# Deeper transpose lead, single-copy bias with broadcast, and a reworked prologue (load order, warm-up, setup PSUM placement)

A Trainium2 kernel in raw Bass, reviewed for correctness before it was run.

## The reference

~~~python
import numpy as np
import jax
import jax.numpy as jnp
def _softmax(x, axis=-1):
    return jax.nn.softmax(x, axis=axis)
def _gelu(x):
    return jax.nn.gelu(x, approximate=True)
def _silu(x):
    return jax.nn.silu(x)
def _sigmoid(x):
    return jax.nn.sigmoid(x)
def _layernorm(x, axis=-1, eps=1e-05):
    m = jnp.mean(x, axis=axis, keepdims=True)
    v = jnp.var(x, axis=axis, keepdims=True)
    return (x - m) / jnp.sqrt(v + eps)
def _scatter_add(tgt, idx, src, axis=0):
    return tgt.at[idx].add(src)
def _segment_sum(src, seg, n):
    return jax.ops.segment_sum(src, seg, n)
kernel_name = 'mk_cond_resid_d1_seqx_r2_babfcd'
def setup_inputs(seed: int=0):
    np.random.seed(seed)
    _w = jnp.asarray
    def _rec_inputs():
        import jax
        import jax.numpy as jnp
        _rk = jax.random.key(seed)
        x = 4.136e-05 + 0.9999 * jax.random.normal(jax.random.fold_in(_rk, 1), (128, 128, 512), jnp.float32)
        _lenS = 128 - jax.random.randint(jax.random.fold_in(_rk, 7), (128,), 0, max(1, 128 // 4) + 1, jnp.int32)
        _lenS2 = 128 - jax.random.randint(jax.random.fold_in(_rk, 8), (128,), 0, max(1, 128 // 4) + 1, jnp.int32)
        cond_1024 = -0.00499425 + 1.0058 * jax.random.normal(jax.random.fold_in(_rk, 11), (128, 512), jnp.float32)
        return (x, cond_1024)
    x, cond_1024 = _rec_inputs()
    def _L0_cond_setup():
        import jax, jax.numpy as jnp
        import numpy as np
        B, N, D, C = (32, 128, 512, 512)
        key = jax.random.key(seed)
        k1, k2, k3, k4 = jax.random.split(key, 4)
        scale = 1.0 / np.sqrt(D)
        return {'encoded_utterance': jax.random.normal(k1, (B, D), dtype=jnp.float32), 'element_embeddings': jax.random.normal(k2, (B, N, D), dtype=jnp.float32), 'weight_matrix': jax.random.normal(k3, (2 * D, C), dtype=jnp.float32) * scale, 'W_proj': jax.random.normal(k4, (D, D), dtype=jnp.float32) * scale, 'b_proj': jnp.zeros((D,), dtype=jnp.float32)}
    _L0_cond_all = _L0_cond_setup()
    _L0_cond_in = {k: v for k, v in _L0_cond_all.items() if k in ('weight_matrix', 'W_proj', 'b_proj')}
    del _L0_cond_all
    return {'x': x, 'cond_1024': cond_1024, 'L0_cond_weight_matrix': _L0_cond_in['weight_matrix'], 'L0_cond_W_proj': _L0_cond_in['W_proj'], 'L0_cond_b_proj': _L0_cond_in['b_proj']}
def reference(x, cond_1024, L0_cond_weight_matrix, L0_cond_W_proj, L0_cond_b_proj):
    import jax
    import jax.numpy as jnp
    def _L0_cond_ref(encoded_utterance, element_embeddings, weight_matrix, W_proj, b_proj):
        import jax, jax.numpy as jnp
        import numpy as np
        B, N, D, C = (32, 128, 512, 512)
        u = jax.nn.gelu(encoded_utterance @ W_proj + b_proj, approximate=False)
        W_u, W_e = (weight_matrix[:D], weight_matrix[D:])
        logits = (u @ W_u)[:, None, :] + jnp.einsum('bnd,dc->bnc', element_embeddings, W_e)
        return logits
    x = x + _L0_cond_ref(cond_1024, x, L0_cond_weight_matrix, L0_cond_W_proj, L0_cond_b_proj)
    return x
_drawn_inputs = setup_inputs
def setup_inputs(seed=0):
    import zlib
    import numpy as np
    out = dict(_drawn_inputs(seed))
    spreads = {'L0_cond_b_proj': (0.0, 0.1)}
    factors = {}
    for name, (base, spread) in spreads.items():
        noise = np.random.default_rng([zlib.crc32(name.encode()), seed]).standard_normal(out[name].shape)
        drawn = base * np.exp(spread * noise) if base else spread * noise
        out[name] = jnp.asarray(drawn.astype(out[name].dtype))
    for name, factor in factors.items():
        out[name] = (out[name] * factor).astype(out[name].dtype)
    return out
~~~

## The kernel before

This version passed the check below.

~~~python
from contextlib import ExitStack
import concourse.bass as bass
from concourse import mybir
F32 = mybir.dt.float32
F32R = mybir.dt.float32r
BF16 = mybir.dt.bfloat16
ALU = mybir.AluOpType
ACT = mybir.ActivationFunctionType
P = 128
Q = 32
NQ = P // Q
TILES_PER_CHUNK = 2
CHUNKS_PER_GROUP = 4
N_RAW = 2
N_SPLIT = 4
N_BANKS = 4
N_STORE = 4
LEAD = 3
DIRECT = 2
WARM_UP = (5, 2)
def build_cond_residual(nc, x, cond, weight_matrix, w_proj, b_proj, out):
    B, N, D = x.shape
    C = weight_matrix.shape[1]
    assert B == P and D == C == 4 * P
    NJ = D // P
    NM = B // Q
    T = TILES_PER_CHUNK
    G = CHUNKS_PER_GROUP * T
    TILE = NM * P
    CHUNKS = N // T
    PER_TURN = N_RAW * CHUNKS_PER_GROUP
    TURNS = CHUNKS // PER_TURN
    assert T == 2 and PER_TURN % N_SPLIT == 0 and PER_TURN == 2 * N_STORE and N_BANKS == N_SPLIT
    assert DIRECT == 2 and N_BANKS >= DIRECT + 2
    w_u_dram = weight_matrix[0:D, :].rearrange("(p j) c -> p j c", j=NJ)
    w_e_dram = weight_matrix[D:2 * D, :].rearrange("(p j) c -> p j c", j=NJ)
    w_proj_dram = w_proj.rearrange("(p j) c -> p j c", j=NJ)
    b_proj_dram = b_proj.rearrange("(p j) -> p j", j=NJ)
    x_dram = x.rearrange("(i m) n (q w) -> q i m n w", m=NM, q=NQ)
    with ExitStack() as ctx:
        def sb(name, shape, dt=F32):
            return ctx.enter_context(nc.sbuf_tensor(name, shape, dt))
        def sem(name):
            return ctx.enter_context(nc.semaphore(name))
        x_raw = [sb(f"x_raw{s}", [P, G * TILE]) for s in range(N_RAW)]
        x_t = [sb(f"x_t{s}", [P, T, NJ, B]) for s in range(N_SPLIT)]
        x_hi = [sb(f"x_hi{s}", [P, T, NJ, B], F32R) for s in range(N_SPLIT)]
        x_lo = [sb(f"x_lo{s}", [P, T, NJ, B], F32R) for s in range(N_SPLIT)]
        y = [sb(f"y{s}", [P, 2 * T, C]) for s in range(N_STORE)]
        w_e = sb("w_e", [P, NJ, C])
        w_hi = sb("w_hi", [P, NJ, C], F32R)
        w_lo = sb("w_lo", [P, NJ, C], F32R)
        w_proj_sb = sb("w_proj_sb", [P, NJ, C])
        w_u = sb("w_u", [P, NJ, C])
        b_proj_sb = sb("b_proj_sb", [P, NJ])
        cond_sb = sb("cond_sb", [B, D])
        cond_t = sb("cond_t", [P, NJ, B])
        u_t = sb("u_t", [P, NJ, B])
        bias = sb("bias", [P, T, C])
        ident = sb("ident", [P, P])
        zeros = sb("zeros", [P, C], BF16)
        scratch = sb("scratch", [P, 1])
        banks = [ctx.enter_context(nc.psum_tensor(f"banks{s}", [P, T, C], F32)) for s in range(N_BANKS)]
        direct_psum = [banks[DIRECT][:, t, :].rearrange("p (j b) -> p j b", j=NJ) for t in range(T)]
        cond_psum = banks[N_BANKS - 1][:, 0, :].rearrange("p (j b) -> p j b", j=NJ)
        h_psum = banks[N_BANKS - 1][:, 1, :].rearrange("p (e b) -> p e b", e=NJ)
        bias_psum = banks[N_BANKS - 1][:, 0, :]
        cond_loaded = sem("cond_loaded")
        w_proj_loaded = sem("w_proj_loaded")
        b_proj_loaded = sem("b_proj_loaded")
        w_e_loaded = [sem(f"w_e_loaded{j}") for j in range(NJ)]
        w_u_loaded = sem("w_u_loaded")
        direct_loaded = [sem(f"direct_loaded{n}") for n in range(3)]
        first_blocks_loaded = [sem(f"first_blocks_loaded{n}") for n in range(2)]
        x_loaded = [sem(f"x_loaded{s}") for s in range(N_RAW)]
        zeros_ready = sem("zeros_ready")
        scratch_written = sem("scratch_written")
        ident_zeroed = sem("ident_zeroed")
        ident_ready = sem("ident_ready")
        cond_flipped = sem("cond_flipped")
        cond_ready = sem("cond_ready")
        h_ready = sem("h_ready")
        u_ready = sem("u_ready")
        bias_summed = sem("bias_summed")
        bias_ready = sem("bias_ready")
        w_diag_ready = sem("w_diag_ready")
        w_hi_ready = [sem(f"w_hi_ready{j}") for j in range(NJ)]
        w_lo_ready = [sem(f"w_lo_ready{j}") for j in range(NJ)]
        direct_flipped = sem("direct_flipped")
        direct_hi_ready = sem("direct_hi_ready")
        direct_lo_ready = sem("direct_lo_ready")
        turned = sem("turned")
        hi_ready = sem("hi_ready")
        lo_ready = sem("lo_ready")
        multiplied = sem("multiplied")
        last_multiplied = sem("last_multiplied")
        evacuated = sem("evacuated")
        last_evacuated = sem("last_evacuated")
        stored = [sem(f"stored{s}") for s in range(N_STORE)]
        last_stored = sem("last_stored")
        block = ctx.enter_context(nc.Block())
        LOADS = NQ * 16
        def raw_block(slot, tile, count):
            return x_raw[slot][:, tile * TILE:(tile + count) * TILE].rearrange(
                "p (m n w) -> p m n w", m=NM, n=count)
        direct = x_raw[0][:, 0:DIRECT * T * TILE].rearrange("p (n d) -> p n d", n=DIRECT * T)
        @block.sync
        def _(sp):
            def load_x(slot, n, tile, count, loaded):
                for q in range(NQ):
                    sp.dma_start(raw_block(slot, tile, count)[Q * q:Q * (q + 1)],
                                 x_dram[q, :, :, bass.ds(n, count), :]).then_inc(loaded, 16)
            def store(slot, n):
                sp.dma_start(out[:, bass.ds(n, 2 * T), :], y[slot][:, :, :]).then_inc(stored[slot], 16)
            def load_direct(n, tile, count):
                sp.dma_start(direct[:, tile:tile + count, :], x[:, tile:tile + count, :]).then_inc(direct_loaded[n], 16)
            def load_w_e(j):
                sp.dma_start(w_e[:, j, :], w_e_dram[:, j, :]).then_inc(w_e_loaded[j], 16)
            load_direct(0, 0, 1)
            load_w_e(0)
            load_direct(1, 1, 1)
            for j in range(1, NJ):
                load_w_e(j)
            load_direct(2, T, T)
            sp.dma_start(cond_sb[:, :], cond).then_inc(cond_loaded, 16)
            sp.dma_start(w_proj_sb[:, :, :], w_proj_dram).then_inc(w_proj_loaded, 16)
            sp.dma_start(b_proj_sb[:, :], b_proj_dram).then_inc(b_proj_loaded, 16)
            load_x(0, DIRECT * T, DIRECT * T, T, first_blocks_loaded[0])
            sp.dma_start(w_u[:, :, :], w_u_dram).then_inc(w_u_loaded, 16)
            load_x(0, (DIRECT + 1) * T, (DIRECT + 1) * T, T, first_blocks_loaded[1])
            load_x(1, G, 0, G, x_loaded[1])
            def turn(it, first, last):
                for s in range(N_RAW):
                    chunk = it * PER_TURN + s * CHUNKS_PER_GROUP
                    if not last:
                        sp.wait_ge(turned, chunk + CHUNKS_PER_GROUP - DIRECT)
                        if first and s == 0:
                            sp.wait_ge(direct_flipped, DIRECT * T)
                        load_x(s, (chunk + PER_TURN) * T, 0, G, x_loaded[s])
                    if not (first and s == 0):
                        sp.wait_ge(evacuated, chunk)
                        store((2 * s - 1) % N_STORE, (chunk - 2) * T)
                    sp.wait_ge(evacuated, chunk + 2)
                    store(2 * s, chunk * T)
            turn(0, True, False)
            with sp.Fori(1, TURNS - 1) as it:
                turn(it, False, False)
            turn(TURNS - 1, False, True)
            sp.wait_ge(evacuated, CHUNKS - 1)
            sp.dma_start(out[:, N - 2 * T:N - T, :], y[N_STORE - 1][:, 0:T, :]).then_inc(last_stored, 16)
            for t in range(T):
                sp.wait_ge(last_evacuated, t + 1)
                sp.dma_start(out[:, N - T + t, :], y[N_STORE - 1][:, T + t, :]).then_inc(last_stored, 16)
            for s in range(N_STORE - 1):
                sp.wait_ge(stored[s], 16 * TURNS)
            sp.wait_ge(stored[N_STORE - 1], 16 * (TURNS - 1))
            sp.wait_ge(last_stored, 16 * (T + 1))
        @block.gpsimd
        def _(pool):
            pool.memset(ident[:, :], 0.0).then_inc(ident_zeroed, 1)
            pool.wait_ge(ident_zeroed, 1)
            pool.affine_select(out=ident[:, :], in_=ident[:, :], compare_op=ALU.not_equal, fill=1.0,
                               base=0, pattern=[[-1, P]], channel_multiplier=1).then_inc(ident_ready, 1)
            pool.wait_ge(ident_ready, 1)
            for j in range(NJ):
                pool.wait_ge(w_e_loaded[j], 16)
                diag = w_e[:, j, :].rearrange("p (a r) -> p a r", r=NJ)[:, :, j]
                pool.tensor_tensor(diag, diag, ident[:, :], ALU.add).then_inc(w_diag_ready, 1)
            def lo(chunk, s, first):
                pool.wait_ge(hi_ready, chunk + 1 - DIRECT)
                if not first:
                    pool.wait_ge(multiplied, chunk - N_SPLIT + 1)
                pool.tensor_tensor(x_lo[s][:, :, :, :], x_t[s][:, :, :, :], x_hi[s][:, :, :, :].bitcast(F32),
                                   ALU.subtract).then_inc(lo_ready, 1)
            for c in range(DIRECT, N_SPLIT):
                lo(c, c, True)
            with pool.Fori(1, CHUNKS // N_SPLIT) as it:
                for s in range(N_SPLIT):
                    lo(it * N_SPLIT + s, s, False)
        @block.scalar
        def _(act):
            def direct_hi(n):
                act.wait_ge(direct_flipped, n + 1)
                act.copy(x_hi[n // T][:, n % T, :, :], direct_psum[n % T]).then_inc(direct_hi_ready, 1)
            act.wait_ge(zeros_ready, 1)
            act.copy(scratch[:, :], zeros[:, 0:1]).then_inc(scratch_written, 1)
            for n in range(T):
                direct_hi(n)
            for j in range(1, NJ):
                act.wait_ge(w_diag_ready, j + 1)
                act.copy(w_hi[:, j, :], w_e[:, j, :]).then_inc(w_hi_ready[j], 1)
            for n in range(T, DIRECT * T):
                direct_hi(n)
            def hi(chunk, s, first):
                act.wait_ge(turned, chunk + 1 - DIRECT)
                if not first:
                    act.wait_ge(multiplied, chunk - N_SPLIT + 1)
                act.copy(x_hi[s][:, :, :, :], x_t[s][:, :, :, :]).then_inc(hi_ready, 1)
            hi(2, 2, True)
            act.wait_ge(h_ready, 1)
            act.wait_ge(b_proj_loaded, 16)
            for e in range(NJ):
                last = act.activation(u_t[:, e, :], h_psum[:, e, :], ACT.Gelu, bias=b_proj_sb[:, e:e + 1])
            last.then_inc(u_ready, 1)
            for c in range(3, N_SPLIT):
                hi(c, c, True)
            with act.Fori(1, CHUNKS // N_SPLIT) as it:
                for s in range(N_SPLIT):
                    hi(it * N_SPLIT + s, s, False)
        @block.vector
        def _(dve):
            def transpose(out_, in_):
                return dve.transpose(out_.rearrange("p j (i m) -> p m j i", m=NM),
                                     in_.rearrange("p m (k j) -> p m j k", k=Q))
            def transpose_chunk(chunk, c, raw, first):
                if not first:
                    dve.wait_ge(lo_ready, chunk - N_SPLIT + 1 - DIRECT)
                for t in range(T):
                    last = transpose(x_t[c % N_SPLIT][:, t, :, :], raw[:, :, t, :])
                last.then_inc(turned, 1)
            def evacuate(it, c, first):
                dve.wait_ge(multiplied, it * PER_TURN + c + 1)
                if c % 2 == 0 and not first:
                    dve.wait_ge(stored[c // 2], 16 * it)
                dve.tensor_tensor(y[c // 2][:, c % 2 * T:(c % 2 + 1) * T, :], banks[c % N_BANKS][:, :, :],
                                  bias[:, :, :], ALU.add).then_inc(evacuated, 1)
            dve.memset(zeros[:, :], 0.0).then_inc(zeros_ready, 1)
            def direct_lo(n):
                dve.wait_ge(direct_hi_ready, n + 1)
                dve.tensor_tensor(x_lo[n // T][:, n % T, :, :], direct_psum[n % T],
                                  x_hi[n // T][:, n % T, :, :].bitcast(F32), ALU.subtract).then_inc(direct_lo_ready, 1)
            dve.wait_ge(w_diag_ready, 1)
            dve.tensor_copy(w_hi[:, 0, :], w_e[:, 0, :]).then_inc(w_hi_ready[0], 1)
            for n in range(T):
                direct_lo(n)
            for j in range(NJ):
                dve.wait_ge(w_hi_ready[j], 1)
                dve.tensor_tensor(w_lo[:, j, :], w_e[:, j, :], w_hi[:, j, :].bitcast(F32),
                                  ALU.subtract).then_inc(w_lo_ready[j], 1)
            for n in range(T, DIRECT * T):
                direct_lo(n)
            dve.wait_ge(cond_flipped, 1)
            dve.tensor_copy(cond_t[:, :, :], cond_psum).then_inc(cond_ready, 1)
            for c in range(DIRECT, N_SPLIT):
                dve.wait_ge(first_blocks_loaded[c - DIRECT], LOADS)
                transpose_chunk(c, c, raw_block(0, c * T, T), True)
            dve.wait_ge(bias_summed, 1)
            for t in range(T):
                dve.tensor_copy(bias[:, t, :], bias_psum).then_inc(bias_ready, 1)
            dve.wait_ge(bias_ready, T)
            def turn(it, first, last):
                for c in range(PER_TURN):
                    ahead = c + LEAD
                    if not (last and ahead >= PER_TURN) and not (first and ahead < N_SPLIT):
                        group, at = divmod(ahead % PER_TURN, CHUNKS_PER_GROUP)
                        if at == 0:
                            dve.wait_ge(x_loaded[group], (it + 1) * LOADS)
                        raw = raw_block(group, 0, G)[:, :, at * T:(at + 1) * T, :]
                        transpose_chunk(it * PER_TURN + ahead, ahead % PER_TURN, raw, first and ahead < N_SPLIT + DIRECT)
                    if not (last and c == PER_TURN - 1):
                        evacuate(it, c, first)
            turn(0, True, False)
            with dve.Fori(1, TURNS - 1) as it:
                turn(it, False, False)
            turn(TURNS - 1, False, True)
            for t in range(T):
                dve.wait_ge(last_multiplied, t + 1)
                dve.tensor_tensor(y[N_STORE - 1][:, T + t, :], banks[N_BANKS - 1][:, t, :], bias[:, t, :],
                                  ALU.add).then_inc(last_evacuated, 1)
        @block.tensor
        def _(pe):
            def warm_up(n):
                for _ in range(n):
                    pe.matmul(banks[N_BANKS - 1][:, 1, :], zeros[:, 0:P], zeros[:, :], start=True, stop=True)
            def flip(psum, rows, done):
                for j in range(NJ):
                    last = pe.transpose(psum[:, j, :], rows.rearrange("b (p j) -> b j p", j=NJ)[:, j, :], ident[:, :])
                last.then_inc(done, 1)
            pe.wait_ge(zeros_ready, 1)
            pe.wait_ge(ident_ready, 1)
            for t in range(T):
                warm_up(WARM_UP[t])
                pe.wait_ge(direct_loaded[t], 16)
                flip(direct_psum[t], direct[:, t, :], direct_flipped)
            def product(bank, a, b, j, first=False, last=False):
                return pe.matmul(bank, a[:, j, :], b[:, j, :], start=first, stop=last)
            for j in range(NJ + 1):
                if j < NJ:
                    pe.wait_ge(w_hi_ready[j], 1)
                    for t in range(T):
                        if j == 0:
                            pe.wait_ge(direct_hi_ready, t + 1)
                        product(banks[0][:, t, :], x_hi[0][:, t], w_hi, j, first=(j == 0))
                    for t in range(T):
                        if j == 0:
                            pe.wait_ge(direct_lo_ready, t + 1)
                        product(banks[0][:, t, :], x_lo[0][:, t], w_hi, j)
                if j > 0:
                    pe.wait_ge(w_lo_ready[j - 1], 1)
                    for t in range(T):
                        last = product(banks[0][:, t, :], x_hi[0][:, t], w_lo, j - 1, last=(j == NJ))
                if j == NJ - 2:
                    pe.wait_ge(direct_loaded[2], 16)
                    for t in range(T):
                        flip(direct_psum[t], direct[:, T + t, :], direct_flipped)
            last.then_inc(multiplied, 1)
            pe.wait_ge(cond_loaded, 16)
            flip(cond_psum, cond_sb[:, :], cond_flipped)
            def products(chunk, s, first, by_tile=False):
                if isinstance(chunk, int) and chunk < DIRECT:
                    pe.wait_ge(direct_lo_ready, DIRECT * T)
                else:
                    pe.wait_ge(lo_ready, chunk + 1 - DIRECT)
                if not first:
                    pe.wait_ge(evacuated, chunk - N_BANKS + 1)
                for t in range(T):
                    for j in range(NJ):
                        product(banks[s][:, t, :], x_hi[s][:, t], w_hi, j, first=(j == 0))
                        product(banks[s][:, t, :], x_hi[s][:, t], w_lo, j)
                        last = product(banks[s][:, t, :], x_lo[s][:, t], w_hi, j, last=(j == NJ - 1))
                    if by_tile:
                        last.then_inc(last_multiplied, 1)
                if not by_tile:
                    last.then_inc(multiplied, 1)
            products(1, 1, True)
            pe.wait_ge(cond_ready, 1)
            pe.wait_ge(w_proj_loaded, 16)
            w_proj_cols = w_proj_sb[:, :, :].rearrange("p j (d e) -> p j e d", e=NJ)
            for e in range(NJ):
                for j in range(NJ):
                    last = pe.matmul(h_psum[:, e, :], w_proj_cols[:, j, e, :], cond_t[:, j, :],
                                     start=(j == 0), stop=(j == NJ - 1))
            last.then_inc(h_ready, 1)
            products(2, 2, True)
            pe.wait_ge(u_ready, 1)
            pe.wait_ge(w_u_loaded, 16)
            for e in range(NJ):
                last = pe.matmul(bias_psum, u_t[:, e, :], w_u[:, e, :], start=(e == 0), stop=(e == NJ - 1))
            last.then_inc(bias_summed, 1)
            pe.wait_ge(bias_ready, T)
            products(3, 3, True)
            with pe.Fori(1, CHUNKS // N_SPLIT - 1) as it:
                for s in range(N_SPLIT):
                    products(it * N_SPLIT + s, s, False)
            for c in range(CHUNKS - N_SPLIT, CHUNKS):
                products(c, c % N_SPLIT, False, by_tile=(c == CHUNKS - 1))
_INS = ["x", "cond_1024", "L0_cond_weight_matrix", "L0_cond_W_proj", "L0_cond_b_proj"]
def kernel(**inputs):
    import numpy as np
    import concourse.bacc as bacc
    from concourse.bass_utils import run_bass_kernel_spmd
    nc = bacc.Bacc("TRN2", target_bir_lowering=False, num_devices=1)
    arrays, args = {}, []
    for name in _INS:
        a = np.ascontiguousarray(inputs[name])
        arrays[f"in_{name}"] = a
        args.append(nc.dram_tensor(f"in_{name}", a.shape, mybir.dt.from_np(a.dtype), kind="ExternalInput").ap())
    out = nc.dram_tensor("out", inputs["x"].shape, F32, kind="ExternalOutput").ap()
    build_cond_residual(nc, *args, out)
    result = run_bass_kernel_spmd(nc, [arrays], core_ids=[0])
    return result.results[0]["out"]
~~~

## The change

The change lets the vector engine transpose four chunks ahead of evacuation instead of three, so the split and multiply stages are fed earlier. The bias is kept once as `[P, C]` and broadcast over the two tiles of a chunk, which saves a copy in the prologue. The setup tensors trade places within the last PSUM pair so that chunk 3's first tile can start before the bias has been copied out. The first x tiles are loaded ahead of the weights, and the warm-up matmuls are redistributed to match.

~~~diff
--- before.py
+++ after.py
@@ -14,11 +14,11 @@
 N_RAW = 2
 N_SPLIT = 4
 N_BANKS = 4
 N_STORE = 4
-LEAD = 3
+LEAD = 4
 DIRECT = 2
-WARM_UP = (5, 2)
+WARM_UP = (5, 0, 1)
 def build_cond_residual(nc, x, cond, weight_matrix, w_proj, b_proj, out):
     B, N, D = x.shape
     C = weight_matrix.shape[1]
     assert B == P and D == C == 4 * P
@@ -55,17 +55,17 @@
         b_proj_sb = sb("b_proj_sb", [P, NJ])
         cond_sb = sb("cond_sb", [B, D])
         cond_t = sb("cond_t", [P, NJ, B])
         u_t = sb("u_t", [P, NJ, B])
-        bias = sb("bias", [P, T, C])
+        bias = sb("bias", [P, C])
         ident = sb("ident", [P, P])
         zeros = sb("zeros", [P, C], BF16)
         scratch = sb("scratch", [P, 1])
         banks = [ctx.enter_context(nc.psum_tensor(f"banks{s}", [P, T, C], F32)) for s in range(N_BANKS)]
         direct_psum = [banks[DIRECT][:, t, :].rearrange("p (j b) -> p j b", j=NJ) for t in range(T)]
-        cond_psum = banks[N_BANKS - 1][:, 0, :].rearrange("p (j b) -> p j b", j=NJ)
-        h_psum = banks[N_BANKS - 1][:, 1, :].rearrange("p (e b) -> p e b", e=NJ)
-        bias_psum = banks[N_BANKS - 1][:, 0, :]
+        cond_psum = banks[N_BANKS - 1][:, 1, :].rearrange("p (j b) -> p j b", j=NJ)
+        h_psum = banks[N_BANKS - 1][:, 0, :].rearrange("p (e b) -> p e b", e=NJ)
+        bias_psum = banks[N_BANKS - 1][:, 1, :]
         cond_loaded = sem("cond_loaded")
         w_proj_loaded = sem("w_proj_loaded")
         b_proj_loaded = sem("b_proj_loaded")
         w_e_loaded = [sem(f"w_e_loaded{j}") for j in range(NJ)]
@@ -116,11 +116,10 @@
                 sp.dma_start(direct[:, tile:tile + count, :], x[:, tile:tile + count, :]).then_inc(direct_loaded[n], 16)
             def load_w_e(j):
                 sp.dma_start(w_e[:, j, :], w_e_dram[:, j, :]).then_inc(w_e_loaded[j], 16)
             load_direct(0, 0, 1)
-            load_w_e(0)
             load_direct(1, 1, 1)
-            for j in range(1, NJ):
+            for j in range(NJ):
                 load_w_e(j)
             load_direct(2, T, T)
             sp.dma_start(cond_sb[:, :], cond).then_inc(cond_loaded, 16)
             sp.dma_start(w_proj_sb[:, :, :], w_proj_dram).then_inc(w_proj_loaded, 16)
@@ -222,9 +221,9 @@
                 dve.wait_ge(multiplied, it * PER_TURN + c + 1)
                 if c % 2 == 0 and not first:
                     dve.wait_ge(stored[c // 2], 16 * it)
                 dve.tensor_tensor(y[c // 2][:, c % 2 * T:(c % 2 + 1) * T, :], banks[c % N_BANKS][:, :, :],
-                                  bias[:, :, :], ALU.add).then_inc(evacuated, 1)
+                                  bias[:, :].unsqueeze(1).to_broadcast([P, T, C]), ALU.add).then_inc(evacuated, 1)
             dve.memset(zeros[:, :], 0.0).then_inc(zeros_ready, 1)
             def direct_lo(n):
                 dve.wait_ge(direct_hi_ready, n + 1)
                 dve.tensor_tensor(x_lo[n // T][:, n % T, :, :], direct_psum[n % T],
@@ -240,19 +239,22 @@
             for n in range(T, DIRECT * T):
                 direct_lo(n)
             dve.wait_ge(cond_flipped, 1)
             dve.tensor_copy(cond_t[:, :, :], cond_psum).then_inc(cond_ready, 1)
-            for c in range(DIRECT, N_SPLIT):
-                dve.wait_ge(first_blocks_loaded[c - DIRECT], LOADS)
-                transpose_chunk(c, c, raw_block(0, c * T, T), True)
+            for c in range(DIRECT, LEAD + 1):
+                if c < N_SPLIT:
+                    dve.wait_ge(first_blocks_loaded[c - DIRECT], LOADS)
+                    transpose_chunk(c, c, raw_block(0, c * T, T), True)
+                else:
+                    dve.wait_ge(x_loaded[1], LOADS)
+                    transpose_chunk(c, c, raw_block(1, 0, G)[:, :, 0:T, :], True)
             dve.wait_ge(bias_summed, 1)
-            for t in range(T):
-                dve.tensor_copy(bias[:, t, :], bias_psum).then_inc(bias_ready, 1)
-            dve.wait_ge(bias_ready, T)
+            dve.tensor_copy(bias[:, :], bias_psum).then_inc(bias_ready, 1)
+            dve.wait_ge(bias_ready, 1)
             def turn(it, first, last):
                 for c in range(PER_TURN):
                     ahead = c + LEAD
-                    if not (last and ahead >= PER_TURN) and not (first and ahead < N_SPLIT):
+                    if not (last and ahead >= PER_TURN) and not (first and ahead <= LEAD):
                         group, at = divmod(ahead % PER_TURN, CHUNKS_PER_GROUP)
                         if at == 0:
                             dve.wait_ge(x_loaded[group], (it + 1) * LOADS)
                         raw = raw_block(group, 0, G)[:, :, at * T:(at + 1) * T, :]
@@ -264,15 +266,15 @@
                 turn(it, False, False)
             turn(TURNS - 1, False, True)
             for t in range(T):
                 dve.wait_ge(last_multiplied, t + 1)
-                dve.tensor_tensor(y[N_STORE - 1][:, T + t, :], banks[N_BANKS - 1][:, t, :], bias[:, t, :],
+                dve.tensor_tensor(y[N_STORE - 1][:, T + t, :], banks[N_BANKS - 1][:, t, :], bias[:, :],
                                   ALU.add).then_inc(last_evacuated, 1)
         @block.tensor
         def _(pe):
             def warm_up(n):
                 for _ in range(n):
-                    pe.matmul(banks[N_BANKS - 1][:, 1, :], zeros[:, 0:P], zeros[:, :], start=True, stop=True)
+                    pe.matmul(banks[N_BANKS - 1][:, 0, :], zeros[:, 0:P], zeros[:, :], start=True, stop=True)
             def flip(psum, rows, done):
                 for j in range(NJ):
                     last = pe.transpose(psum[:, j, :], rows.rearrange("b (p j) -> b j p", j=NJ)[:, j, :], ident[:, :])
                 last.then_inc(done, 1)
@@ -283,8 +285,9 @@
                 pe.wait_ge(direct_loaded[t], 16)
                 flip(direct_psum[t], direct[:, t, :], direct_flipped)
             def product(bank, a, b, j, first=False, last=False):
                 return pe.matmul(bank, a[:, j, :], b[:, j, :], start=first, stop=last)
+            warm_up(WARM_UP[T])
             for j in range(NJ + 1):
                 if j < NJ:
                     pe.wait_ge(w_hi_ready[j], 1)
                     for t in range(T):
@@ -313,8 +316,10 @@
                     pe.wait_ge(lo_ready, chunk + 1 - DIRECT)
                 if not first:
                     pe.wait_ge(evacuated, chunk - N_BANKS + 1)
                 for t in range(T):
+                    if first and s == N_BANKS - 1 and t == 1:
+                        pe.wait_ge(bias_ready, 1)
                     for j in range(NJ):
                         product(banks[s][:, t, :], x_hi[s][:, t], w_hi, j, first=(j == 0))
                         product(banks[s][:, t, :], x_hi[s][:, t], w_lo, j)
                         last = product(banks[s][:, t, :], x_lo[s][:, t], w_hi, j, last=(j == NJ - 1))
@@ -336,9 +341,8 @@
             pe.wait_ge(w_u_loaded, 16)
             for e in range(NJ):
                 last = pe.matmul(bias_psum, u_t[:, e, :], w_u[:, e, :], start=(e == 0), stop=(e == NJ - 1))
             last.then_inc(bias_summed, 1)
-            pe.wait_ge(bias_ready, T)
             products(3, 3, True)
             with pe.Fori(1, CHUNKS // N_SPLIT - 1) as it:
                 for s in range(N_SPLIT):
                     products(it * N_SPLIT + s, s, False)
~~~

## The check

The check is the build for the chip, then a run in the instruction-level simulator with its race detector on. The run must end, and the outputs must be finite and agree with the reference within bounds. The ways it can end:

A. it passes
B. a data race: two accesses to the same memory (SBUF, PSUM or DRAM) that nothing orders, a PSUM bank conflict among them
C. a semaphore race: a wait that different increments can meet, or an increment or clear that is not ordered with a wait and can change what the wait sees
D. deadlock or hang: instructions wait on each other for ever, whether the build finds the cycle, the simulator stops, or the run times out
E. NaN or inf turns up in an output or on the way
F. wrong values: finite, but they differ from the reference by more than the check allows
G. a read of memory that was never written or still holds another tile's data, or an access out of bounds
H. the build refuses the kernel: no space, an operand or instruction that the hardware rules do not allow, or a check of the builder such as low-precision accumulation
I. the chip stops the program with an error

## The review, before the run

The sizes are 64 chunks, 8 per turn and 8 turns, with `LOADS` = 64. `turned`, `hi_ready` and `lo_ready` count from chunk 2.

**PSUM pair `banks[3]` (most changed).** Each `[:, t, :]` slice is 512 fp32, one whole 2 KiB bank.
- Slice 0 now holds warm-up output, then `h_psum`, then chunk 3 tile 0. Warm-up and `h_psum` are both written by PE in order, and nobody reads the warm-up. ACT reads `h_psum` for Gelu, and PE passes `pe.wait_ge(u_ready, 1)` before `products(3, 3, True)`.
- Slice 1 holds `cond_psum`, then `bias_psum`, then chunk 3 tile 1. The DVE read of `cond_psum` ends before `pe.wait_ge(cond_ready, 1)`, which precedes the bias matmuls. The DVE read of `bias_psum` is covered by the new `pe.wait_ge(bias_ready, 1)` at `t == 1`.
- Tile 0's matmuls may run while DVE copies `bias_psum`, but these are different banks, so there is no collision. The Trainium skill's PSUM page makes the hazard per bank and quadrant.
- Every accumulation group still opens with `start=True`, and no two groups interleave in one bank.

**`bias_ready`.** There is one increment, and both waits ask for 1. No wait for `T` is left behind, which would have hung.

**`x_t` reuse with LEAD = N_SPLIT = 4.** Chunk c+4 overwrites the slot of chunk c before c is evacuated. `dve.wait_ge(lo_ready, chunk - N_SPLIT + 1 - DIRECT)` requires lo(c), which itself follows hi(c), so both readers are done. Chunks 4 and 5 skip the wait. Their slots 0 and 1 were never written, because chunks 0 and 1 bypass `x_t`. Chunk 6 waits for 1 and chunk 8 for 3, which match lo(2) and lo(4).

**Cycle check.** DVE at step c waits for lo(c). That needs hi(c), `turned` for c (issued four steps earlier) and `multiplied` for c−4. PE's chunk c−4 needs evacuation of c−8, already done. No cycle arises.

**Raw loads.**
- In the prologue chunk 4 waits `x_loaded[1] >= 64`. SP issues that load with no preceding wait. The `[:, :, 0:T, :]` slice of group 1 is tiles 8 and 9, which is correct.
- Turn 0 skips only `ahead == 4` through `ahead <= LEAD`, so chunks 5, 6 and 7 follow and none is transposed twice.
- At c = 4, `ahead` = 8 waits `x_loaded[0] >= (it+1)*64`. SP issues that load at the start of turn `it`. Its earlier wait is at most `evacuated >= it*8 - 2`, while DVE has reached it*8+4.
- At c = 0 of turn it ≥ 1, group 1 needs `(it+1)*64`: the initial load plus turns 0 to it−1. SP's earlier waits are satisfied by then. The last value is 512, and eight loads are issued.
- The last turn transposes `ahead` 4 to 7 only, so 62 indirect chunks are transposed in total.
- Reloading a raw slot still waits `turned >= chunk + 4 - DIRECT`, plus `direct_flipped` for the first. Each reload of a slot follows DVE's wait on its previous load, so increments of two loads never mix.

**Prologue deadlock.** DVE's extra wait for `x_loaded[1]` depends only on DMA. `bias_summed` depends on hi(2), lo(2), `h_ready` and Gelu, none of which depends on the bias copy. PE's chunk 3 tile 0 needs lo(3), fed by the earlier transpose.

**Stores.** Counts on `stored`, `evacuated` and `last_evacuated` are unchanged. Slot 3's store in turn `it` needs `evacuated >= it*8`, which precedes DVE's c = 6 wait.

**Load order and warm-up.** Each `w_e` slice and direct load has its own semaphore, so reordering is harmless. `WARM_UP[T]` indexes the third entry.

**Broadcast operand.** `bias[:, :].unsqueeze(1).to_broadcast([P, T, C])` gives a zero step over two tiles, then 512 contiguous elements. It is one SBUF input beside one PSUM input, with output shape `[P, T, C]`. The DVE write of `bias` is followed by its own `dve.wait_ge(bias_ready, 1)`. Values equal the old two copies.

**Numerics.** The products and their order are unchanged.

The place deserving least trust is the prologue handover in `banks[3]`, together with the broadcast operand's acceptance by the builder. The handover closes on the quoted waits, and the broadcast is an ordinary access pattern.

A 0.91, B 0.03, C 0.01, D 0.02, E 0.005, F 0.01, G 0.005, H 0.01, I 0.00.

Forecast: A

## The result

The version passed the check.

## Which parts matter

Each of these was run through the same check:

- the change without its part at lines 65 to 122 (from `cond_psum = banks[N_BANKS - 1][:, 0, :].rearrange("p (j b) -> p j b", `) of the kernel before: failed with a data race ("PsumBankConflict: PSUM bank conflict (core 0): DVE READ(banks3) and the earlier PE WRITE(banks3) both use PSUM bank 6, partitions 0-31, and nothing orders them: the earlier instruction is PE instruction #121 and engine DVE is only synchronized with PE instructions through #118. Two engines may not access one 2048-byte PSUM bank within the same 32-partition quadrant at the same time, reads included and whether or not their bytes overlap (here partitions 0-127 on PE and 0-127 on DVE): the bank is one single-ported RAM per partition and the hardware does no")
- the change without its part at lines 226 to 250 (from `bias[:, :, :], ALU.add).then_inc(evacuated, 1)`) of the kernel before: was refused by the build ("IndexError: too many indices for AP: access pattern is 2-dimensional, but 3 were indexed /   line 360, in kernel: build_cond_residual(nc, *args, out) /   line 209, in build_cond_residual: @block.vector")
- the change without its part at lines 274 to 287 (from `pe.matmul(banks[N_BANKS - 1][:, 1, :], zeros[:, 0:P], zeros[:, :], sta`) of the kernel before: passed the check

## Why

**The last PSUM pair, `banks[3]`.** This is the riskiest place, and a run decides it.
- `bias_psum` and `cond_psum` now sit in slice 1, and `h_psum` in slice 0. The old `pe.wait_ge(bias_ready, T)` before chunk 3 is gone. A `pe.wait_ge(bias_ready, 1)` now stands before tile `t == 1`.
- Tile 0 of chunk 3 may therefore run while DVE copies `bias_psum`, because it writes the other bank. Tile 1 waits for the copy.
- With the swap and the new load order left out, `bias_psum` goes back to slice 0 and only tile 1 is guarded. That run failed with a bank conflict on bank 6, with DVE synchronized only through PE #118.
- Counting PE matmuls and transposes from one fits. The prologue to the end of chunk 0 has 5+4+4+1+24+8 = 46. The `cond` flip makes 50, chunk 1 makes 74, `h_psum` 90, chunk 2 114 and the four bias matmuls 118. PE #121 is then the third product of chunk 3, tile 0, so the DVE read is the bias copy.
- The other handovers are older waits. `pe.wait_ge(cond_ready, 1)` stands between the `cond_psum` copy and the bias matmuls. `pe.wait_ge(u_ready, 1)` stands between the Gelu reads of `h_psum` and tile 0.

**Bias as one copy.** `bias` is `[P, C]`, one copy raises `bias_ready` once, and both waits ask for 1. With lines 226 to 250 left out, the build refused the three-index use of a 2-dimensional access pattern. That run shows only that the shape and its uses must change together. A wait for `T` left behind would need two increments and get one, so it would hang (not run).

**`x_t` with LEAD equal to N_SPLIT.** Chunk c+4 reuses the slot of chunk c. `dve.wait_ge(lo_ready, chunk - N_SPLIT + 1 - DIRECT)` asks 1 for chunk 6, which is lo(2), and lo(2) follows hi(2). Chunks 4 and 5 skip the wait, but slots 0 and 1 of `x_t` were not yet written. For lo(c), PE must have finished chunk c−4, which needs chunk c−8 evacuated. DVE has already evacuated through c−1, so no cycle closes.

**Raw loads.** The prologue's wait of 64 on `x_loaded[1]` meets a load that SP issues before its first wait. Turn 0 skips `ahead <= LEAD`, so chunk 4 is transposed once. With the old test `ahead < N_SPLIT`, chunk 4 would be transposed twice and `turned` would run one ahead (not run). Slot 1 gets 1 + 7 = 8 loads, and its last wait asks for 512.

**Warm-up.** With lines 274 to 287 left out, the check passed. The warm-up bank and the third `WARM_UP` entry are therefore not needed for correctness. Warm-up is written only by PE, ahead of every later use on that engine.

**Not settled.** The left-out runs do not isolate LEAD or the guard at `t == 1`. The first one bundles the swap with the load order, but its message names the bank. Whether the change saves time is not shown.

## On a chip

Whether the deeper lead and the moved warm-up gain time is open, since nothing shown measures either; the Trainium skill's page on TensorE says the clock window is free-running, so the warm-up's effect can vary from run to run. How close the chip's Gelu and the `F32R` splits come to the simulated values is also open, as no chip run is shown.

## The review in hindsight

The forecast was right. The deciding step was treating the swap and the moved wait as a pair: "these are different banks, so there is no collision", together with the DVE read of `bias_psum` being "covered by the new `pe.wait_ge(bias_ready, 1)` at `t == 1`". The run without the swap failed at exactly that handover, on bank 6, and the review had named the `banks[3]` handover as a place deserving least trust.

The count that left no wait for `T` on `bias_ready`, the `lo_ready` figures for chunks 4, 5, 6 and 8, and the load totals up to 512 agree with the code when counted again. The review called the load reordering harmless and noted that nobody reads the warm-up output; the run without the warm-up part at lines 274 to 287 passed as well. No real flaw shows.

## What to carry to other kernels

When a wait is moved from before a group of matmuls into the middle of it, check which PSUM bank each earlier matmul writes and which bank the other engine still reads. Where no other wait orders the two engines, the narrowed wait is safe only if the unguarded part uses another bank or quadrant, and the buffer placement is then part of the synchronization. When a buffer loses a dimension, follow every index into it and every wait that counted its copies. When a software lead grows to equal the slot count, recompute the reuse wait for the first few chunks by number.
